# A change to a kernel

A Trainium2 kernel in Tile for eight cores. Each change is traced through the code before it is run; then its result is given, and at the end why.

## The inputs

From the reference program:

~~~python
kernel_name = 'mk_sandwich_d2_jaxref_r8_bdbc2e'
~~~

The reference program's inputs, by name, type and shape, before any split over the cores:

~~~text
L0_attn_hidden_states: bfloat16 [16, 256, 128]
L0_attn_Wq: bfloat16 [128, 128]
L0_attn_bq: bfloat16 [128]
L0_attn_Wk: bfloat16 [128, 128]
L0_attn_bk: bfloat16 [128]
L0_attn_Wv: bfloat16 [128, 128]
L0_attn_bv: bfloat16 [128]
L0_attn_Wo: bfloat16 [128, 128]
L0_attn_bo: bfloat16 [128]
L0_attn_ln_w: bfloat16 [128]
L0_attn_ln_b: bfloat16 [128]
L0_ffn_shared_w1: bfloat16 [512, 128]
L0_ffn_shared_w2: bfloat16 [128, 512]
L0_ffn_experts_w1: bfloat16 [8, 512, 128]
L0_ffn_experts_w2: bfloat16 [8, 128, 512]
L0_ffn_gate_w: bfloat16 [8, 128]
L1_attn_w_v: bfloat16 [128, 128]
L1_attn_b_v: bfloat16 [128]
L1_attn_w_wqk: bfloat16 [128, 256]
L1_attn_b_wqk: bfloat16 [256]
L1_attn_w_qk: bfloat16 [128, 256]
L1_attn_b_qk: bfloat16 [256]
L1_attn_w_out: bfloat16 [128, 128]
L1_attn_b_out: bfloat16 [128]
L1_attn_w_pos_embedding: bfloat16 [127]
L1_attn_pos_embedding: bfloat16 [511]
L1_ffn_Wr: bfloat16 [128, 16]
L1_ffn_Wg: bfloat16 [16, 128, 64]
L1_ffn_Wu: bfloat16 [16, 128, 64]
L1_ffn_Wd: bfloat16 [16, 64, 128]
L1_ffn_Sg: bfloat16 [128, 128]
L1_ffn_Su: bfloat16 [128, 128]
L1_ffn_Sd: bfloat16 [128, 128]
~~~

## The kernel

This version passes the check below.

~~~python
from itertools import zip_longest
import numpy as np
import concourse.bass as bass
import concourse.tile as tile
from concourse import mybir
F32 = mybir.dt.float32
BF = mybir.dt.bfloat16
ACT = mybir.ActivationFunctionType
OP = mybir.AluOpType
AX = mybir.AxisListType
PSUM = bass.MemoryType.PSUM
EPS = 1e-5
NB = 2
S = 256
D = 128
NH = 16
HD = 8
def input_shard_spec():
    eight = ("core_a", "core_b", "hbm")
    return {
        "L0_attn_hidden_states": (eight, None, None),
        "L0_ffn_experts_w1": (eight, None, None),
        "L0_ffn_experts_w2": (eight, None, None),
    }
def const_table():
    p = np.arange(128)
    bf = np.zeros((128, 384), np.float32)
    bf[p, p] = 1.0
    bf[0, 128:256] = 1.0
    bf[p, 256 + 127 - p] = 1.0
    words = (bf.view(np.uint32) >> 16).astype(np.uint16).view(np.float32)
    rest = np.zeros((128, 8), np.float32)
    rest[p, (p // HD) % 4] = 1.0
    rest[:, 4:6] = -0.5
    rest[:, 6] = EPS
    rest[:, 7] = EPS * EPS
    return np.concatenate([words, rest], axis=1)
class Net:
    def __init__(self, tc, ins, outs):
        self.tc, self.nc, self.outs = tc, tc.nc, outs
        self.starting, self.sides, self.rest, self.stT, self.loT = [], [], [None] * NB, [None] * NB, [None] * NB
        self.xT, self.G, self.CT, self.qk1 = [None] * NB, [None] * NB, [None] * NB, [None] * NB
        self.fill_from, self.xs, self.shift, self.fill = 3, [None] * NB, [None] * NB, []
        self.ins = {k: v[tuple(slice(None) for _ in v.shape)] for k, v in ins.items()}
    def load(self, cp):
        nc, ins = self.nc, self.ins
        t = lambda shape, dt, name: cp.tile(shape, dt, name=name)
        sync, act, gp = nc.sync, nc.scalar, nc.gpsimd
        self.x_bf = t([128, NB, 2, D], BF, "x_bf")
        xin = ins["L0_attn_hidden_states"]
        sync.dma_start(out=self.x_bf[:, 0], in_=xin[0].rearrange("(p i) d -> p i d", i=2))
        self.wqkv = t([128, 3, D], BF, "wqkv")
        self.cst = t([128, 200], F32, "cst")
        act.dma_start(out=self.cst[:], in_=nc.inline_tensor(const_table(), name="const_table")[:, :])
        self.lnwb = t([128, 2], BF, "lnwb")
        self.bqkv = t([128, 3 * D], BF, "bqkv")
        nc.vector.memset(self.bqkv[:], 0.0)
        sync.dma_start(out=self.lnwb[:, 0:1], in_=ins["L0_attn_ln_w"].unsqueeze(1))
        sync.dma_start(out=self.lnwb[:, 1:2], in_=ins["L0_attn_ln_b"].unsqueeze(1))
        for i, n in enumerate(("Wq", "Wk", "Wv")):
            sync.dma_start(out=self.wqkv[:, i], in_=ins["L0_attn_" + n][:, :])
        gp.dma_start(out=self.x_bf[:, 1], in_=xin[1].rearrange("(p i) d -> p i d", i=2))
        for i, n in enumerate(("bq", "bk", "bv")):
            sync.dma_start(out=self.bqkv[0:1, i * D:(i + 1) * D], in_=ins["L0_attn_" + n].unsqueeze(0))
        cb = self.cst[:].bitcast(BF)
        self.ident, self.row0, self.flip = cb[:, 0:128], cb[:, 128:256], cb[:, 256:384]
        self.maskf = self.cst[:, 192:196]
        self.nhalf = self.cst[:, 196:198]
        self.epsc = self.cst[:, 198:200]
        self.selm = t([128, 4, S], BF, "selm")
        gp.tensor_copy(self.selm[:], self.maskf.unsqueeze(2).broadcast_to([128, 4, S]))
        self.v1 = []
        for layer in range(2):
            row = []
            for b in range(NB):
                v = t([128, 2, NH, HD + 1], BF, f"v1_{layer}_{b}")
                gp.memset(v[:], 1.0)
                row.append(v)
            self.v1.append(row)
        self.vlh = [t([128, 2, NH, 2, HD + 1], BF, f"vlh{b}") for b in range(NB)]
        self.Cpad = [t([128, 2, 128], BF, f"Cpad{b}") for b in range(NB)]
        self.lnwbf = t([128, 2], F32, "lnwbf")
        nc.vector.tensor_copy(self.lnwbf[:], self.lnwb[:])
        self.bo = t([128, D], BF, "bo")
        sync.dma_start(out=self.bo[:], in_=ins["L0_attn_bo"].partition_broadcast(128))
        self.wo = t([128, D], BF, "wo")
        sync.dma_start(out=self.wo[:], in_=ins["L0_attn_Wo"][:, :])
        self.w1n = t([128, 2, 4, D], BF, "w1n")
        self.w2n = t([128, 2, 512], BF, "w2n")
        sync.dma_start(out=self.w1n[:, 0], in_=ins["L0_ffn_experts_w1"][0].rearrange("(p c) d -> p c d", c=4))
        sync.dma_start(out=self.w2n[:, 0], in_=ins["L0_ffn_experts_w2"][0])
        sync.dma_start(out=self.w1n[:, 1], in_=ins["L0_ffn_shared_w1"].rearrange("(p c) d -> p c d", c=4))
        sync.dma_start(out=self.w2n[:, 1], in_=ins["L0_ffn_shared_w2"][:, :])
        self.gw = t([128, D], BF, "gw")
        gp.memset(self.gw[:], 0.0)
        sync.dma_start(out=self.gw[0:8, :], in_=ins["L0_ffn_gate_w"][:, :])
        for b in range(NB):
            gp.memset(self.vlh[b][:], 0.0)
            gp.memset(self.Cpad[b][:], 0.0)
        self.selc = t([128, 8, 128], BF, "selc")
        gp.tensor_copy(self.selc[:].rearrange("p c (a f) -> p (c a) f", a=2), self.ident[:, 0:16].unsqueeze(2).broadcast_to([128, 16, 64]))
        self.wv1 = t([128, D], BF, "wv1")
        sync.dma_start(out=self.wv1[:], in_=ins["L1_attn_w_v"][:, :])
        self.wwqk = t([128, 2 * D], BF, "wwqk")
        sync.dma_start(out=self.wwqk[:], in_=ins["L1_attn_w_wqk"][:, :])
        self.wgqk = t([128, 2 * D], BF, "wgqk")
        sync.dma_start(out=self.wgqk[:], in_=ins["L1_attn_w_qk"][:, :])
        self.wout = t([128, D], BF, "wout")
        sync.dma_start(out=self.wout[:], in_=ins["L1_attn_w_out"][:, :])
        self.b1v = t([128, D], BF, "b1v")
        sync.dma_start(out=self.b1v[:], in_=ins["L1_attn_b_v"].partition_broadcast(128))
        self.b1o = t([128, D], BF, "b1o")
        sync.dma_start(out=self.b1o[:], in_=ins["L1_attn_b_out"].partition_broadcast(128))
        bq4 = t([128, 8], BF, "bq4")
        sync.dma_start(out=bq4[:, 0:2], in_=ins["L1_attn_b_wqk"].rearrange("(i p) -> p i", p=128))
        sync.dma_start(out=bq4[:, 2:4], in_=ins["L1_attn_b_qk"].rearrange("(i p) -> p i", p=128))
        sync.dma_start(out=bq4[:, 4:6], in_=ins["L1_attn_pos_embedding"][0:256].rearrange("(i p) -> p i", p=128))
        for h in range(2):
            sync.dma_start(out=bq4[h * 64:(h + 1) * 64, 6:7], in_=ins["L1_attn_w_pos_embedding"][0:64].unsqueeze(1))
        self.bq4r = bq4
        self.bq4 = t([128, 4], F32, "bq4f")
        self.posb = t([128, 3], F32, "posb")
        self.wr = t([128, 16], BF, "wr")
        sync.dma_start(out=self.wr[:], in_=ins["L1_ffn_Wr"][:, :])
        self.wg = t([128, 18, 64], BF, "wg")
        self.wu = t([128, 18, 64], BF, "wu")
        self.wd = t([128, 9, D], BF, "wd")
        for w, n, s in ((self.wg, "Wg", "Sg"), (self.wu, "Wu", "Su")):
            sync.dma_start(out=w[:, 16:18].rearrange("p a f -> p (a f)"), in_=ins["L1_ffn_" + s][:, :])
            sync.dma_start(out=w[:, 0:16], in_=ins["L1_ffn_" + n].rearrange("e d f -> d e f"))
        sync.dma_start(out=self.wd[:, 8], in_=ins["L1_ffn_Sd"][:, :])
        for h in range(2):
            sync.dma_start(out=self.wd[h * 64:(h + 1) * 64, 0:8],
                           in_=ins["L1_ffn_Wd"].rearrange("(c two) f d -> two f c d", two=2)[h])
        self.wt = [t([128, 2, 4, 128], BF, f"wt{e}") for e in range(2)]
        self.wall = t([128, 8, 2, 4, 128], BF, "wall")
        self.gwt = t([128, 8], BF, "gwt")
        self.rz = t([128, NB, 4, 32], F32, "rz")
        self.x1 = [t([128, 2, D], F32, f"xres{b}") for b in range(NB)]
    def prep_small(self):
        nc = self.nc
        ps = self.pp.tile([128, 128], BF, name="prep_ps", tag="ps1")
        nc.tensor.transpose(ps[:], self.gw[:], self.ident)
        nc.vector.tensor_copy(self.gwt[:], ps[:, 0:8])
        pf = self.pp.tile([128, 4], F32, name="flip_ps", tag="ps1")
        nc.tensor.matmul(pf[:, 0:3], self.flip, self.bq4r[:, 4:7], start=True, stop=True)
        nc.vector.tensor_copy(self.bq4[:], self.bq4r[:, 0:4])
        nc.vector.tensor_copy(self.posb[:, 0:1], pf[:, 1:2])
        nc.vector.tensor_copy(self.posb[:, 1:2], pf[:, 0:1])
        nc.vector.tensor_copy(self.posb[:, 2:3], pf[:, 2:3])
    def prep_w(self, e):
        nc = self.nc
        for half in range(2):
            ps = self.pp.tile([128, 4, 128], BF, name="prepw_ps", tag="ps1")
            for c in range(4):
                src = self.w2n[:, e].rearrange("p (q c) -> p c q", c=4)[:, c] if half else self.w1n[:, e, c]
                nc.tensor.transpose(ps[:, c], src, self.ident)
            nc.vector.tensor_copy(self.wt[e][:, half], ps[:])
    def prepare(self):
        yield 1.8
        self.prep_w(0)
        self.spread()
        yield 1.8
        self.prep_w(1)
        yield 1.8
        self.prep_small()
    def spread(self):
        with self.tc.collective(replica_groups=[list(range(8))], shared_outs=[self.wall[:]], sems=1) as cc:
            (recv,) = cc.sems
            flat = lambda a: a.rearrange("p a c q -> p (a c q)")
            cc.remote_dma_broadcast_einops(self.wall[:].rearrange("p r a c q -> p r (a c q)"), flat(self.wt[0][:]), remote_sem=recv, repeat="R p f -> S p R f")
            cc.wait_inc(recv, 16, acquire=[self.wall[:]])
    def weights(self, e, half):
        return self.wt[1][:, half] if e == 8 else self.wall[:, e, half]
    def stats(self, y, n, tag):
        nc, wp = self.nc, self.wp
        st = wp.tile([128, n, 6], F32, name="bnst", tag=tag + "st")
        mv = wp.tile([128, n, 2], F32, name="bnmv", tag=tag + "mv")
        for i in range(n):
            nc.vector.bn_stats(st[:, i], y[:, i])
        for i in range(n):
            nc.vector.bn_aggr(mv[:, i], st[:, i])
        return mv
    def rstd(self, mv, tag):
        nc, wp = self.nc, self.wp
        rs = wp.tile([128, 2], F32, name="rs", tag=tag + "rs")
        ve = wp.tile([128, 2], F32, name="ve", tag=tag + "ve")
        nc.vector.tensor_scalar(ve[:], mv[:, :, 1], EPS, None, OP.add)
        nc.gpsimd.tensor_tensor(rs[:], ve[:], self.nhalf, OP.pow)
        return rs
    def add_ln(self, b, y, x_in):
        nc, wp = self.nc, self.wp
        mv = self.stats(y, 2, "a")
        rs = self.rstd(mv, "a")
        for i in range(2):
            nc.vector.scalar_tensor_tensor(self.x1[b][:, i], y[:, i], rs[:, i:i + 1], x_in[:, i], OP.mult, OP.add)
        if self.shift[b] is None:
            self.shift[b] = wp.tile([128, 2], F32, name=f"shift{b}", bufs=1)
            nc.gpsimd.tensor_tensor(self.shift[b][:], mv[:, :, 0], rs[:], OP.mult)
        else:
            sh = wp.tile([128, 2], F32, name="sh", tag="sh")
            nc.gpsimd.tensor_tensor(sh[:], mv[:, :, 0], rs[:], OP.mult)
            nc.gpsimd.tensor_tensor(self.shift[b][:], self.shift[b][:], sh[:], OP.add)
    def ln(self, b):
        nc, wp = self.nc, self.wp
        mv = self.stats(self.x1[b], 2, "b")
        return mv, self.rstd(mv, "b")
    def attend(self, b, qT, kz, v1, bias=None, before=None, lag=3):
        nc = self.nc
        av = None
        todo = []
        state = {"first": True}
        def weigh(n):
            for kt, gp, jp, ex in todo[:n]:
                for gg in range(2):
                    for jj in range(2):
                        h = 4 * (2 * gp + gg) + 2 * jp + jj
                        for qt in range(2):
                            nc.tensor.matmul(av[:, qt, h], ex[:, gg, jj, qt * 128:(qt + 1) * 128], v1[:, kt, h],
                                             start=state["first"], stop=True, skip_group_check=True)
                            state["first"] = False
            del todo[:n]
        for c in range(8):
            kt, gp, jp = c // 4, c % 2, (c // 2) % 2
            sim = self.bp.tile([128, 2, 2, S], F32, name="sim", tag="big")
            for jj in range(2):
                for gg in range(2):
                    g, j = 2 * gp + gg, 2 * jp + jj
                    r = slice(32 * g, 32 * g + 32)
                    nc.tensor.matmul(sim[:, gg, jj], kz[r, j, kt * 128:(kt + 1) * 128], qT[r, :], start=True, stop=True)
            ex = self.wp.tile([128, 2, 2, S], BF, name="ex", tag="ex", bufs=6)
            nc.scalar.activation(ex[:], sim[:], ACT.Exp, bias=0.0 if bias is None else bias[:, kt:kt + 1])
            todo.append((kt, gp, jp, ex))
            if before is not None and c in before:
                before[c]()
            if c % 2 and c >= lag:
                if av is None:
                    av = self.pp.tile([128, 2, NH, HD + 1], F32, name="av", tag=f"ps{b}")
                weigh(2)
            yield 0.904
        self.rest[b] = lambda: (weigh(len(todo)), av)[1]
    def tick(self, dt):
        for side in self.sides:
            side[0] -= dt
        while self.sides:
            side = min(self.sides, key=lambda s: s[0])
            if side[0] > 0:
                break
            self.advance(side)
    def advance(self, side):
        with self.tc.high_priority(offset=400):
            dt = next(side[1], None)
        if dt is None:
            self.sides.remove(side)
        else:
            side[0] += dt
    def launch(self, gen):
        self.starting.append([0, gen])
    def run(self, main):
        for dt in main:
            self.tick(dt)
        for side in self.starting:
            self.sides.append(side)
            self.advance(side)
        self.starting = []
    def until(self, ready):
        while not ready():
            self.tick(max(0, min(s[0] for s in self.sides)))
    def normalise(self, av, rz, out):
        nc = self.nc
        nc.vector.reciprocal(rz, av[:, :, :, HD])
        nc.vector.tensor_tensor(out, av[:, :, :, 0:HD], rz.unsqueeze(3).broadcast_to([128, 2, NH, HD]), OP.mult)
    def transpose2(self, b, src, dst):
        nc = self.nc
        ps = self.pp.tile([128, 2, 128], BF, name="tp", tag=f"ps{b}")
        for i in range(2):
            nc.tensor.transpose(ps[:, i], src[:, i], self.ident)
        nc.vector.tensor_copy(dst, ps[:].rearrange("p i q -> p (i q)"))
    def start(self):
        nc, wp = self.nc, self.wp
        T = 4
        x = self.x_bf[:].rearrange("p b i d -> p (b i) d")
        st = wp.tile([128, T, 6], F32, name="st0", bufs=1)
        mv = wp.tile([128, T, 2], F32, name="mv0", bufs=1)
        rs = wp.tile([128, 2, T], F32, name="rs0", bufs=1)
        sd = wp.tile([128, 2, T], F32, name="sd0", bufs=1)
        dummy = wp.tile([128, 2], F32, name="dummy", bufs=1)
        nc.vector.memset(dummy[:], 0.0)
        nc.scalar.activation(dummy[:, 0:1], dummy[:, 1:2], ACT.Sqrt)
        self.L = wp.tile([128, T, D], F32, name="L", bufs=1)
        xi = wp.tile([128, T, D], BF, name="xi", bufs=1)
        self.qT0, self.kz0 = [None] * NB, [None] * NB
        def one(b):
            bs = slice(2 * b, 2 * b + 2)
            for i in (2 * b, 2 * b + 1):
                nc.vector.bn_stats(st[:, i], x[:, i])
                nc.vector.bn_aggr(mv[:, i], st[:, i])
            nc.scalar.activation(sd[:, 1, bs], mv[:, bs, 1], ACT.Sqrt, bias=self.epsc[:, 1:2], scale=1.0 + EPS)
            nc.scalar.activation(sd[:, 0, bs], mv[:, bs, 1], ACT.Sqrt, bias=self.epsc[:, 0:1])
            nc.vector.reciprocal(rs[:, 1, bs], sd[:, 1, bs])
            for i in (2 * b, 2 * b + 1):
                nc.vector.tensor_scalar(xi[:, i], x[:, i], mv[:, i, 0:1], rs[:, 1, i:i + 1], OP.subtract, OP.mult)
            yield
            xps = self.pp.tile([128, 2, 128], BF, name="xps", tag=f"ps{b}")
            for i in range(2):
                nc.tensor.transpose(xps[:, i], xi[:, 2 * b + i], self.ident)
            xT = wp.tile([128, S], BF, name="xT0")
            nc.vector.tensor_scalar(xT[:], xps[:].rearrange("p i q -> p (i q)"), self.lnwbf[:, 0:1], self.lnwbf[:, 1:2], OP.mult, OP.add)
            yield
            ss = wp.tile([128, 2, 32], F32, name="ss0")
            qk = wp.tile([128, 2, 2 * D], BF, name="qk0")
            qkv = self.bp.tile([128, 2, 512], F32, name="qkvps", tag="big")
            pss = [qkv[:, i, 0:3 * D] for i in range(2)]
            for i in range(2):
                nc.tensor.matmul(pss[i], self.row0, self.bqkv[:], start=True, stop=False)
            for i in range(2):
                nc.tensor.matmul(pss[i], xT[:, i * 128:(i + 1) * 128], self.wqkv[:].rearrange("p a d -> p (a d)"), start=False, stop=True)
            for i in range(2):
                sq = wp.tile([128, 2 * D], F32, name="sq0")
                nc.scalar.activation(sq[:], pss[i][:, 0:2 * D], ACT.Square)
                nc.vector.reduce_sum(ss[:, i], sq[:].rearrange("p (h d) -> p h d", d=HD), axis=AX.X)
            nrm = wp.tile([128, 2, 32], F32, name="nrm0")
            rn = wp.tile([128, 2, 32], F32, name="rn0")
            nc.scalar.activation(nrm[:], ss[:], ACT.Sqrt)
            nc.vector.reciprocal(rn[:], nrm[:])
            for i in range(2):
                nc.vector.scalar_tensor_tensor(qk[:, i].rearrange("p (h d) -> p h d", d=HD), rn[:, i].unsqueeze(2).broadcast_to([128, 32, HD]), 1e12,
                                               pss[i][:, 0:2 * D].rearrange("p (h d) -> p h d", d=HD), OP.min, OP.mult)
            for i in range(2):
                nc.scalar.copy(self.v1[0][b][:, i, :, 0:HD], pss[i][:, 2 * D:].rearrange("p (h d) -> p h d", d=HD))
            yield
            tps = self.pp.tile([128, 2, 2, 128], BF, name="qkT", tag=f"ps{b}")
            for a in range(2):
                for i in range(2):
                    nc.tensor.transpose(tps[:, a, i], qk[:, i, a * D:(a + 1) * D], self.ident)
            qT = wp.tile([128, S], BF, name=f"qT0_{b}", bufs=1)
            kz = wp.tile([128, 4, S], BF, name=f"kz0_{b}", bufs=1)
            nc.scalar.copy(qT[:], tps[:, 0].rearrange("p i q -> p (i q)"))
            kT = tps[:, 1].rearrange("p i q -> p (i q)")
            nc.vector.tensor_tensor(kz[:], kT.unsqueeze(1).broadcast_to([128, 4, S]), self.selm[:], OP.mult)
            self.qT0[b], self.kz0[b] = qT, kz
        for _ in zip_longest(*(one(b) for b in range(NB))):
            pass
        gp = nc.gpsimd
        nm = wp.tile([128, T], F32, name="nm0", bufs=1)
        self.Lh = wp.tile([128, T, D], BF, name="Lh", bufs=1)
        self.Ll = wp.tile([128, T, D], BF, name="Ll", bufs=1)
        nc.vector.reciprocal(rs[:, 0], sd[:, 0])
        gp.tensor_scalar(nm[:], mv[:, :, 0], -1.0, None, OP.mult)
        for i in range(T):
            gp.tensor_scalar(self.L[:, i], x[:, i], nm[:, i:i + 1], rs[:, 0, i:i + 1], OP.add, OP.mult)
            gp.tensor_tensor(self.L[:, i], self.L[:, i], self.bo[:], OP.add)
            gp.tensor_copy(self.Lh[:, i], self.L[:, i])
            gp.tensor_tensor(self.Ll[:, i], self.L[:, i], self.Lh[:, i], OP.subtract)
    def settle(self, b, stage, name):
        wp = self.wp
        yield 1.8
        av = self.rest[b]()
        st = wp.tile([128, 2, NH, HD], BF, name=f"state{name}", tag="state")
        self.normalise(av, self.rz[:, b, stage].rearrange("p (q h) -> p q h", q=2), st[:])
        yield 1.9
        sT = wp.tile([128, S], BF, name=f"stateT{name}", tag="stateT")
        self.transpose2(b, st[:].rearrange("p q h d -> p q (h d)"), sT[:])
        self.stT[b] = sT
        yield 0.7
    def l0_step(self, b, step):
        yield from self.attend(b, self.qT0[b], self.kz0[b], self.v1[0][b])
        self.launch(self.l0_after1(b) if step == 0 else self.l0_after2(b))
    def l0_after1(self, b):
        self.qT0[b] = None
        yield from self.settle(b, 0, "1")
        self.qT0[b] = self.stT[b]
    def l0_after2(self, b):
        nc = self.nc
        yield from self.settle(b, 1, "2")
        sT = self.stT[b]
        ops = self.pp.tile([128, 2, D], F32, name="ops", tag=f"ps{b}")
        for i in range(2):
            nc.tensor.matmul(ops[:, i], self.ident, self.Lh[:, 2 * b + i], start=True, stop=False)
            nc.tensor.matmul(ops[:, i], self.ident, self.Ll[:, 2 * b + i], start=False, stop=False)
            nc.tensor.matmul(ops[:, i], sT[:, i * 128:(i + 1) * 128], self.wo[:], start=False, stop=True)
        self.add_ln(b, ops, self.x_bf[:, b])
        yield from self.normed_T(b, True)
        self.l0_gate(b)
    def normed_T(self, b, split):
        nc, wp = self.nc, self.wp
        mv, rs = self.ln(b)
        hi = wp.tile([128, 2, D], BF, name="xhi", tag="xhi")
        xT = wp.tile([128, S], BF, name="xTn", tag="xTn")
        for i in range(2):
            nc.vector.tensor_scalar(hi[:, i], self.x1[b][:, i], mv[:, i, 0:1], rs[:, i:i + 1], OP.subtract, OP.mult)
        if split:
            nm = wp.tile([128, 2], F32, name="nmx", tag="nmx")
            xn = wp.tile([128, 2, D], F32, name="xn", tag="xn")
            nc.gpsimd.tensor_scalar(nm[:], mv[:, :, 0], -1.0, None, OP.mult)
            for i in range(2):
                nc.gpsimd.tensor_scalar(xn[:, i], self.x1[b][:, i], nm[:, i:i + 1], rs[:, i:i + 1], OP.add, OP.mult)
        yield 5.0 if split else 6.0
        ps = self.pp.tile([128, 2, 128], BF, name="xnps", tag=f"ps{b}")
        for i in range(2):
            nc.tensor.transpose(ps[:, i], hi[:, i], self.ident)
        if not split:
            nc.vector.tensor_copy(xT[:].rearrange("p (q i) -> p i q", i=2), ps[:])
            self.xT[b] = xT
            yield 0.7
            return
        nc.vector.tensor_copy(xT[:], ps[:].rearrange("p i q -> p (i q)"))
        self.xT[b] = xT
        lo = wp.tile([128, 2, D], BF, name="xlo", tag="xlo")
        loT = wp.tile([128, S], BF, name="xloT", tag="xloT")
        nc.vector.tensor_tensor(lo[:], xn[:], hi[:], OP.subtract)
        yield 0.9
        self.transpose2(b, lo, loT[:])
        self.loT[b] = loT
        yield 0.7
    def gate_logits(self, b, w, n):
        nc = self.nc
        ps = self.pp.tile([128, 2, n], F32, name="glps", tag=f"ps{b}")
        for i in range(2):
            for a, x in enumerate((self.xT[b], self.loT[b])):
                nc.tensor.matmul(ps[:, i], x[:, i * 128:(i + 1) * 128], w[:], start=(a == 0), stop=(a == 1))
        return ps
    def l0_gate(self, b):
        nc, wp = self.nc, self.wp
        lg = self.gate_logits(b, self.gwt, 8)
        m8 = wp.tile([128, 2, 8], F32, name="m8", tag="m8")
        mid = wp.tile([128, 2], F32, name="mid", tag="mid")
        th = wp.tile([128, 2, 8], F32, name="th8", tag="th8")
        G = wp.tile([128, 2, 8], F32, name="G", tag="G")
        for i in range(2):
            nc.vector.max(m8[:, i], lg[:, i])
        nc.vector.tensor_tensor(mid[:], m8[:, :, 0], m8[:, :, 1], OP.add)
        nc.vector.tensor_scalar(mid[:], mid[:], -0.5, None, OP.mult)
        for i in range(2):
            nc.scalar.activation(th[:, i], lg[:, i], ACT.Tanh, bias=mid[:, i:i + 1])
        nc.vector.tensor_scalar(th[:], th[:], 0.5, 0.5, OP.mult, OP.add)
        for i in range(2):
            nc.vector.scalar_tensor_tensor(G[:, i], lg[:, i], m8[:, i, 1:2], th[:, i], OP.is_ge, OP.mult)
        self.G[b] = G
    def l0_ffn(self, b):
        nc, wp = self.nc, self.wp
        xT = self.xT[b]
        acc = wp.tile([128, 2, D], F32, name="facc", tag="facc")
        todo = []
        def down(e, hs, yp):
            for i in range(2):
                for c in range(4):
                    nc.tensor.matmul(yp[:, i], hs[:, c, i * 128:(i + 1) * 128], self.weights(e, 1)[:, c], start=(c == 0), stop=(c == 3))
            if e == 8:
                nc.vector.tensor_copy(acc[:], yp[:])
            else:
                for i in range(2):
                    nc.vector.scalar_tensor_tensor(acc[:, i], yp[:, i], self.G[b][:, i, e:e + 1], acc[:, i], OP.mult, OP.add)
        for n, e in enumerate((8, 0, 1, 2, 3, 4, 5, 6, 7, None, None)):
            if e is not None:
                hp = self.fp.tile([128, 4, S], F32, name="hp", tag="hp")
                for c in range(4):
                    nc.tensor.matmul(hp[:, c], self.weights(e, 0)[:, c], xT[:], start=True, stop=True)
                hs = wp.tile([128, 4, S], BF, name="hs", tag="hs", bufs=4)
                nc.scalar.activation(hs[:], hp[:], ACT.Silu)
                todo.append((e, hs))
            if n > 1:
                yp = self.fp.tile([128, 2, D], F32, name="yp", tag="yp")
                if todo[0][0] != 8:
                    self.until(lambda: self.G[b] is not None)
                down(*todo.pop(0), yp)
            yield 1.07
        self.xT[b] = None
        self.launch(self.l1_pre(b, acc))
    def l1_pre(self, b, acc):
        nc, wp = self.nc, self.wp
        self.add_ln(b, acc, self.x1[b][:])
        yield from self.normed_T(b, False)
        xT = self.xT[b]
        v1, vlh = self.v1[1][b], self.vlh[b]
        qT, kz = [None, None], [None, None]
        for a, w in ((1, self.wwqk), (0, self.wgqk)):
            bi = 2 if a == 0 else 0
            pq = self.pp.tile([128, 2, S], F32, name="pq", tag=f"ps{b}")
            for c in (1, 0):
                nc.tensor.matmul(pq[:, c], w[:, c * D:(c + 1) * D], xT[:], start=True, stop=True)
            kb = wp.tile([128, S], BF, name="kb", tag=f"kb{a}")
            nc.vector.tensor_scalar(kb[:], pq[:, 1], self.bq4[:, bi + 1:bi + 2], None, OP.add)
            q = wp.tile([128, S], BF, name="q1", tag=f"q1{a}")
            nc.vector.tensor_scalar(q[:], pq[:, 0], self.bq4[:, bi:bi + 1], None, OP.add)
            k = wp.tile([128, 4, S], BF, name="k1", tag=f"k1{a}")
            nc.vector.tensor_tensor(k[:], kb[:].unsqueeze(1).broadcast_to([128, 4, S]), self.selm[:], OP.mult)
            qT[a], kz[a] = q, k
            if a == 1:
                yield 1.2
            if a == 1:
                vp = self.pp.tile([128, 2, D], F32, name="v1ps", tag=f"ps{b}")
                for i in range(2):
                    nc.tensor.matmul(vp[:, i], xT[:, i * 128:(i + 1) * 128], self.wv1[:], start=True, stop=True)
                for i in range(2):
                    nc.vector.tensor_tensor(v1[:, i, :, 0:HD], vp[:, i].rearrange("p (h d) -> p h d", d=HD),
                                            self.b1v[:].rearrange("p (h d) -> p h d", d=HD), OP.add)
                for hf in range(2):
                    hs = slice(hf * 64, (hf + 1) * 64)
                    nc.gpsimd.tensor_copy(vlh[hs, :, :, hf], v1[hs])
                yield 0.9
        self.qk1[b] = (qT, kz)
    def l1_attn(self, b):
        nc, wp = self.nc, self.wp
        qT, kz = self.qk1[b]
        v1, vlh = self.v1[1][b], self.vlh[b]
        exs = []
        for gp in range(2):
            sim = self.bp.tile([128, 2, 2, 4, 64], F32, name="wsim", tag="big")
            for i in range(2):
                for j in range(4):
                    for gg in range(2):
                        for hf in range(2):
                            r = slice(32 * (2 * gp + gg), 32 * (2 * gp + gg) + 32)
                            w0 = i * 128 + hf * 64
                            nc.tensor.matmul(sim[hf * 64:(hf + 1) * 64, gg, i, j], kz[1][r, j, w0:w0 + 64], qT[1][r, w0:w0 + 64],
                                             start=True, stop=True)
            ex = wp.tile([128, 2, 2, 4, 64], BF, name="wex", tag="wex")
            nc.scalar.activation(ex[:], sim[:], ACT.Exp, bias=self.posb[:, 2:3], scale=HD ** -0.5)
            exs.append(ex)
            yield 1.0
        wT = wp.tile([128, S], BF, name="wT", tag="wT")
        wst = wp.tile([128, 2, NH, HD], BF, name="wst", tag="wst")
        def weigh():
            wav = self.pp.tile([128, NH, 2, HD + 1], F32, name="wav", tag=f"ps{b}")
            for gp in range(2):
                for i in range(2):
                    for gg in range(2):
                        for j in range(4):
                            h = 4 * (2 * gp + gg) + j
                            nc.tensor.matmul(wav[64 * i:64 * i + 64, h], exs[gp][:, gg, i, j], vlh[:, i, h].rearrange("p a d -> p (a d)"),
                                             start=(gp + gg + j == 0), stop=True, skip_group_check=True)
            rzw = self.rz[:, b, 3].rearrange("p (f h) -> p h f", f=2)
            nc.vector.reciprocal(rzw, wav[:, :, :, HD])
            nc.vector.tensor_tensor(wst[:].rearrange("p f h d -> p h f d"), wav[:, :, :, 0:HD], rzw.unsqueeze(3).broadcast_to([128, NH, 2, HD]), OP.mult)
        def turn():
            wps = self.pp.tile([128, 2, 128], BF, name="wtp", tag=f"ps{b}")
            for f in range(2):
                nc.tensor.transpose(wps[:, f], wst[:, f].rearrange("p h d -> p (h d)"), self.ident)
            nc.vector.tensor_copy(wT[:].rearrange("p (i f q) -> p f i q", i=2, f=2), wps[:].rearrange("p f (i q) -> p f i q", i=2))
        yield from self.attend(b, qT[0], kz[0], v1, bias=self.posb, before={1: weigh, 4: turn}, lag=5)
        self.xT[b] = None
        self.launch(self.l1_after(b, wT))
    def l1_after(self, b, wT):
        nc, wp = self.nc, self.wp
        yield from self.settle(b, 2, "3")
        sT = self.stT[b]
        ops = self.pp.tile([128, 2, D], F32, name="ops1", tag=f"ps{b}")
        for i in range(2):
            nc.tensor.matmul(ops[:, i], self.row0, self.b1o[:], start=True, stop=False)
            for a, z in enumerate((wT, sT)):
                nc.tensor.matmul(ops[:, i], z[:].rearrange("p (q i) -> p i q", i=2)[:, i], self.wout[:], start=False, stop=(a == 1))
        self.add_ln(b, ops, self.x1[b][:])
        yield from self.normed_T(b, True)
        yield from self.l1_gate(b)
    def l1_gate(self, b):
        nc, wp = self.nc, self.wp
        lg = self.gate_logits(b, self.wr, 16)
        m8 = wp.tile([128, 2, 8], F32, name="m8b", tag="m8")
        nm = wp.tile([128, 2], F32, name="nm", tag="nm")
        th = wp.tile([128, 2, 16], F32, name="th16", tag="th16")
        zs = wp.tile([128, 2], F32, name="zs", tag="zs")
        mk = wp.tile([128, 2, 16], F32, name="mk", tag="mk")
        C = self.Cpad[b]
        for i in range(2):
            nc.vector.max(m8[:, i], lg[:, i])
        nc.vector.tensor_scalar(nm[:], m8[:, :, 0], -0.5, None, OP.mult)
        for i in range(2):
            nc.scalar.activation(th[:, i], lg[:, i], ACT.Tanh, bias=nm[:, i:i + 1], scale=0.5)
        for i in range(2):
            nc.vector.tensor_scalar(mk[:, i], lg[:, i], m8[:, i, 1:2], None, OP.is_ge)
        nc.vector.tensor_scalar(th[:], th[:], -0.5, 0.5, OP.mult, OP.add)
        nc.vector.reciprocal(th[:], th[:])
        nc.vector.tensor_scalar(th[:], th[:], -1.0, None, OP.add)
        nc.vector.reduce_sum(zs[:], th[:], axis=AX.X)
        nc.vector.tensor_tensor(mk[:], mk[:], th[:], OP.mult)
        nc.vector.reciprocal(zs[:], zs[:])
        nc.vector.tensor_tensor(C[:, :, 0:16], mk[:], zs[:].unsqueeze(2).broadcast_to([128, 2, 16]), OP.mult)
        yield 3.0
        CT = wp.tile([128, S], BF, name="CT", tag="CT")
        self.transpose2(b, C, CT[:])
        self.CT[b] = CT
    def l1_ffn(self, b, mine):
        nc, wp = self.nc, self.wp
        xT = self.xT[b]
        p = wp.tile([128, 9, S], BF, name="p1", tag="p1")
        h = wp.tile([128, 8, S], BF, name="h1", tag="h1")
        for (c0, c1) in ((8, 9), (0, 2), (2, 4), (4, 6), (6, 8)):
            n = c1 - c0
            gu = self.bp.tile([128, 2, 2, S], F32, name="gu", tag="big")
            for a, w in enumerate((self.wg, self.wu)):
                for c in range(c0, c1):
                    nc.tensor.matmul(gu[:, a, c - c0], w[:, 2 * c:2 * c + 2].rearrange("p a f -> p (a f)"), xT[:], start=True, stop=True)
            sg = wp.tile([128, 2, S], BF, name="sg", tag="sg", bufs=3)
            nc.scalar.activation(sg[:, 0:n], gu[:, 0, 0:n], ACT.Silu)
            nc.vector.tensor_tensor(p[:, c0:c1], gu[:, 1, 0:n], sg[:, 0:n], OP.mult)
            yield 0.6
        self.until(lambda: self.CT[b] is not None)
        CT = self.CT[b]
        cb = [self.bp.tile([128, 4, S], F32, name="cb", tag="big") for _ in range(2)]
        cs = wp.tile([128, 4, S], BF, name="cs", tag="cs")
        yp = self.bp.tile([128, 2, 512], F32, name="yp1", tag="big")
        def down(c, src):
            for i in range(2):
                nc.tensor.matmul(yp[:, i, 0:D], src[:, i * 128:(i + 1) * 128], self.wd[:, c], start=(c == 8), stop=(c == 7))
        for q, c in ((0, 0), (1, 0), (0, 2), (1, 2)):
            for d in range(c, c + 2):
                nc.tensor.matmul(cb[q][:, d], self.selc[:, 4 * q + d], CT[:], start=True, stop=True)
            if q:
                nc.scalar.copy(cs[:, c:c + 2], cb[q][:, c:c + 2])
        down(8, p[:, 8])
        for q, c in ((0, 0), (0, 2), (1, 0), (1, 2)):
            nc.vector.tensor_tensor(h[:, 4 * q + c:4 * q + c + 2], (cs if q else cb[0])[:, c:c + 2], p[:, 4 * q + c:4 * q + c + 2], OP.mult)
        for c in range(8):
            down(c, h[:, c])
        yp = yp[:, :, 0:D]
        mv = self.stats(yp, 2, "a")
        rs = self.rstd(mv, "a")
        yield 0.5
        t = wp.tile([128, 2, D], F32, name="lnt2", tag="lnt")
        sh = wp.tile([128, 2], F32, name="sh2", tag="sh")
        nc.gpsimd.tensor_tensor(sh[:], mv[:, :, 0], rs[:], OP.mult)
        nc.gpsimd.tensor_tensor(sh[:], self.shift[b][:], sh[:], OP.add)
        for i in range(2):
            nc.vector.scalar_tensor_tensor(t[:, i], yp[:, i], rs[:, i:i + 1], self.x1[b][:, i], OP.mult, OP.add)
        for i in range(2):
            nc.vector.tensor_scalar(mine[:, i], t[:, i], sh[:, i:i + 1], None, OP.subtract)
def kernel(tc, ins, outs):
    nc = tc.nc
    out = outs[0]
    net = Net(tc, ins, outs)
    with tc.sbuf_pool(name="const", bufs=1) as cp:
        net.load(cp)
        mine = cp.tile([128, NB, 2, D], BF, name="mine")
        every = [cp.tile([128, 8, 2 * D], BF, name=f"every{b}") for b in range(NB)]
        with tc.sbuf_pool(name="work", bufs=2) as wp, tc.psum_pool(name="ps", bufs=1) as pp:
            net.wp, net.pp = wp, pp
            order = tc.manual_schedule(engines={mybir.EngineType.PE})
            with tc.psum_pool(name="big", bufs=3) as bp:
                net.bp = bp
                order.__enter__()
                net.start()
                net.sides.append([0, net.prepare()])
                for step in range(2):
                    for b in range(NB):
                        net.until(lambda: net.qT0[b] is not None)
                        net.run(net.l0_step(b, step))
            with tc.psum_pool(name="ffn", bufs=2, reuse_waits="tile") as fp:
                net.fp = fp
                for b in range(NB):
                    net.until(lambda: net.xT[b] is not None)
                    net.run(net.l0_ffn(b))
            with tc.psum_pool(name="big1", bufs=3, reuse_waits="tile") as bp:
                net.bp = bp
                for b in range(NB):
                    net.until(lambda: net.qk1[b] is not None)
                    net.run(net.l1_attn(b))
                for b in range(NB):
                    net.until(lambda: net.xT[b] is not None)
                    net.run(net.l1_ffn(b, mine[:, b]))
                    with tc.collective(replica_groups=[list(range(8))], shared_outs=[every[b][:]], sems=1) as cc:
                        (recv,) = cc.sems
                        cc.remote_dma_broadcast_einops(every[b][:], mine[:, b].rearrange("p i d -> p (i d)"), remote_sem=recv, repeat="R p f -> S p R f")
                        cc.wait_inc(recv, 16, acquire=[every[b][:]])
                    nc.sync.dma_start(out=out[:, :, :].rearrange("(r b) (p i) d -> b p r (i d)", b=NB, i=2)[b], in_=every[b][:])
                order.__exit__(None, None, None)
~~~

## The check

Each version is built for the chip and then run in the instruction-level simulator with its race detector on. The run must end, and the outputs must be finite and agree with the reference within bounds. A version can fail by a data race, a semaphore race, a deadlock, NaN or inf, wrong values, a read of memory that it has not written, or a refusal by the build. The simulator fills memory that was never written with NaN and refuses most reads of bytes that still belong to an earlier tile. Tile gives a tile its slot at its first write; tiles of one tag take their slots in the order in which the code first writes them, while other ready work may be reordered; a deadlock over slots is found when the kernel is built. The race detector takes semaphore waits and drains, with what follows from them, as order. Queue order serves between TensorE's matmuls and transposes, except in the row-tile case below; on another engine it does not order a compute instruction's write after an earlier compute instruction's read, whatever the distance. It also counts as data races, when nothing orders them, two engines on one PSUM bank and 32-partition quadrant, reads included; two matmuls from different row tiles of one tiling mode into one bank and quadrant; and two Pool instructions in which different Q7 cores both read or both write the same 16 partitions, the cores being counted from each operand's start partition. A wait on an engine's compute instruction covers its earlier compute instructions. Most reads of SBUF or PSUM bytes last written under another tensor's name are refused, padding included.

## Change 1, to the kernel above

~~~diff
--- before.py
+++ after.py
@@ -40,7 +40,7 @@
         self.tc, self.nc, self.outs = tc, tc.nc, outs
         self.starting, self.sides, self.rest, self.stT, self.loT = [], [], [None] * NB, [None] * NB, [None] * NB
         self.xT, self.G, self.CT, self.qk1 = [None] * NB, [None] * NB, [None] * NB, [None] * NB
-        self.fill_from, self.xs, self.shift, self.fill = 3, [None] * NB, [None] * NB, []
+        self.weighed, self.shift = 0, [None] * NB
         self.ins = {k: v[tuple(slice(None) for _ in v.shape)] for k, v in ins.items()}
     def load(self, cp):
         nc, ins = self.nc, self.ins
@@ -135,6 +135,8 @@
         self.wt = [t([128, 2, 4, 128], BF, f"wt{e}") for e in range(2)]
         self.wall = t([128, 8, 2, 4, 128], BF, "wall")
         self.gwt = t([128, 8], BF, "gwt")
+        self.ones = t([128, 128], BF, "ones")
+        gp.memset(self.ones[:], 1.0)
         self.rz = t([128, NB, 4, 32], F32, "rz")
         self.x1 = [t([128, 2, D], F32, f"xres{b}") for b in range(NB)]
     def prep_small(self):
@@ -289,7 +291,7 @@
         nc.scalar.activation(dummy[:, 0:1], dummy[:, 1:2], ACT.Sqrt)
         self.L = wp.tile([128, T, D], F32, name="L", bufs=1)
         xi = wp.tile([128, T, D], BF, name="xi", bufs=1)
-        self.qT0, self.kz0 = [None] * NB, [None] * NB
+        self.qT0, self.kz0, self.q0 = [None] * NB, [None] * NB, [None] * NB
         def one(b):
             bs = slice(2 * b, 2 * b + 2)
             for i in (2 * b, 2 * b + 1):
@@ -339,6 +341,7 @@
             kT = tps[:, 1].rearrange("p i q -> p (i q)")
             nc.vector.tensor_tensor(kz[:], kT.unsqueeze(1).broadcast_to([128, 4, S]), self.selm[:], OP.mult)
             self.qT0[b], self.kz0[b] = qT, kz
+            self.q0[b] = qT
         for _ in zip_longest(*(one(b) for b in range(NB))):
             pass
         gp = nc.gpsimd
@@ -544,6 +547,7 @@
     def l1_after(self, b, wT):
         nc, wp = self.nc, self.wp
         yield from self.settle(b, 2, "3")
+        self.weighed += 1
         sT = self.stT[b]
         ops = self.pp.tile([128, 2, D], F32, name="ops1", tag=f"ps{b}")
         for i in range(2):
@@ -553,6 +557,112 @@
         self.add_ln(b, ops, self.x1[b][:])
         yield from self.normed_T(b, True)
         yield from self.l1_gate(b)
+    def check_sums(self, flag):
+        gp, wp = self.nc.gpsimd, self.wp
+        rz = self.rz[:].rearrange("p b s n -> p (b s n)")
+        n = NB * 4 * 32
+        lo = wp.tile([128, n], F32, name="in_lo", bufs=1)
+        hi = wp.tile([128, n], F32, name="in_hi", bufs=1)
+        gp.tensor_scalar(lo[:], rz, 1e-26, None, OP.is_gt)
+        gp.tensor_scalar(hi[:], rz, 1e26, None, OP.is_lt)
+        gp.tensor_tensor(lo[:], lo[:], hi[:], OP.mult)
+        while n > 1:
+            n //= 2
+            gp.tensor_tensor(lo[:, 0:n], lo[:, 0:n], lo[:, n:2 * n], OP.mult)
+        gp.tensor_copy(flag, lo[:, 0:1])
+    def count(self, flags):
+        nc, wp = self.nc, self.wp
+        ps = self.pp.tile([128, 8], F32, name="good_ps", tag="ps0")
+        nc.tensor.matmul(ps[0:1, :], self.ones[:, 0:1], flags, start=True, stop=True)
+        least = wp.tile([1, 1], mybir.dt.int32, name="least", bufs=1)
+        nc.vector.tensor_reduce(least[:], ps[0:1, :], axis=AX.X, op=OP.min)
+        return least
+    def key_rows(self):
+        nc, wp = self.nc, self.wp
+        ps = self.sp.tile([128, 4, S], F32, name="rows_ps", tag="sim")
+        dg = wp.tile([128, 3, 128], BF, name="dg", bufs=1)
+        for a in range(3):
+            nc.vector.tensor_scalar(dg[:, a], self.ident, self.posb[:, a:a + 1], None, OP.mult)
+            nc.tensor.matmul(ps[:, a, 0:128], self.ones[:], dg[:, a], start=True, stop=True)
+        self.grow = wp.tile([128, 1, S], F32, name="grow", bufs=1)
+        self.wrow = wp.tile([128, 2, S], F32, name="wrow", bufs=1)
+        for a in range(2):
+            nc.vector.tensor_copy(self.grow[:, 0, a * 128:(a + 1) * 128], ps[:, a, 0:128])
+        nc.vector.memset(self.wrow[:], -1e30)
+        for qt in range(2):
+            for hf in range(2):
+                w = 2 * qt + hf
+                nc.vector.tensor_copy(self.wrow[64 * hf:64 * hf + 64, qt, 64 * w:64 * w + 64], ps[64 * hf:64 * hf + 64, 2, 0:64])
+    def attend_max(self, b, qT, kz, v1, bias=None, scale=1.0):
+        nc, wp = self.nc, self.wp
+        av = self.pp.tile([128, 2, NH, HD + 1], F32, name="avm", tag=f"ps{b}")
+        for qt in range(2):
+            for g in range(4):
+                r = slice(32 * g, 32 * g + 32)
+                sim = self.sp.tile([128, 4, S], F32, name="simm", tag="sim")
+                for j in range(4):
+                    nc.tensor.matmul(sim[:, j], qT[r, qt * 128:(qt + 1) * 128], kz[r, j, :], start=True, stop=True)
+                z = wp.tile([128, 4, S], F32, name="zm", tag="zm")
+                if bias is None:
+                    nc.vector.tensor_copy(z[:], sim[:])
+                else:
+                    row = bias[:, min(qt, bias.shape[1] - 1)]
+                    nc.vector.scalar_tensor_tensor(z[:], sim[:], scale, row.unsqueeze(1).broadcast_to([128, 4, S]), OP.mult, OP.add)
+                nm = wp.tile([128, 4], F32, name="nmm", tag="nmm")
+                nc.vector.reduce_max(nm[:], z[:], axis=AX.X)
+                nc.vector.tensor_scalar(nm[:], nm[:], -1.0, None, OP.mult)
+                ex = wp.tile([128, 4, S], BF, name="exm", tag="exm")
+                for j in range(4):
+                    nc.scalar.activation(ex[:, j], z[:, j], ACT.Exp, bias=nm[:, j:j + 1])
+                pt = self.sp.tile([128, 4, 2, 128], BF, name="exps", tag="ext")
+                for j in range(4):
+                    for kt in range(2):
+                        nc.tensor.transpose(pt[:, j, kt], ex[:, j, kt * 128:(kt + 1) * 128], self.ident)
+                exT = wp.tile([128, 4, 2, 128], BF, name="exTm", tag="exTm")
+                nc.vector.tensor_copy(exT[:], pt[:])
+                for j in range(4):
+                    for kt in range(2):
+                        nc.tensor.matmul(av[:, qt, 4 * g + j], exT[:, j, kt], v1[:, kt, 4 * g + j], start=(kt == 0), stop=(kt == 1),
+                                         skip_group_check=True)
+        return av
+    def window_max(self, b):
+        wp = self.wp
+        qT, kz = self.qk1[b]
+        av = self.attend_max(b, qT[1], kz[1], self.v1[1][b], self.wrow, HD ** -0.5)
+        wst = wp.tile([128, 2, NH, HD], BF, name="wstm", tag="wstm")
+        self.normalise(av, self.rz[:, b, 3].rearrange("p (q h) -> p q h", q=2), wst[:])
+        wT = wp.tile([128, S], BF, name="wTm", tag="wTm")
+        self.transpose2(b, wst[:].rearrange("p q h d -> p q (h d)"), wT[:])
+        return wT
+    def again(self, mine):
+        tc = self.tc
+        self.xT, self.G, self.CT, self.qk1 = [None] * NB, [None] * NB, [None] * NB, [None] * NB
+        self.shift = [None] * NB
+        drain = lambda: self.until(lambda: not self.sides)
+        with tc.psum_pool(name="safe0", bufs=2) as self.sp:
+            self.key_rows()
+            for b in range(NB):
+                for after, qT in ((self.l0_after1, self.q0[b]), (self.l0_after2, None)):
+                    av = self.attend_max(b, qT or self.stT[b], self.kz0[b], self.v1[0][b])
+                    self.rest[b] = lambda av=av: av
+                    for _ in after(b):
+                        pass
+        with tc.psum_pool(name="safef", bufs=2) as self.fp:
+            for b in range(NB):
+                self.run(self.l0_ffn(b))
+            drain()
+        with tc.psum_pool(name="safe1", bufs=2) as self.sp:
+            for b in range(NB):
+                wT = self.window_max(b)
+                qT, kz = self.qk1[b]
+                av = self.attend_max(b, qT[0], kz[0], self.v1[1][b], self.grow)
+                self.rest[b] = lambda av=av: av
+                for _ in self.l1_after(b, wT):
+                    pass
+        with tc.psum_pool(name="safeg", bufs=3) as self.bp:
+            for b in range(NB):
+                self.run(self.l1_ffn(b, mine[b]))
+            drain()
     def l1_gate(self, b):
         nc, wp = self.nc, self.wp
         lg = self.gate_logits(b, self.wr, 16)
@@ -631,8 +741,16 @@
     net = Net(tc, ins, outs)
     with tc.sbuf_pool(name="const", bufs=1) as cp:
         net.load(cp)
-        mine = cp.tile([128, NB, 2, D], BF, name="mine")
-        every = [cp.tile([128, 8, 2 * D], BF, name=f"every{b}") for b in range(NB)]
+        width = [2 * D + 2, 2 * D]
+        packed = [cp.tile([128, width[b]], BF, name=f"mine{b}") for b in range(NB)]
+        mine = [packed[b][:, 0:2 * D].rearrange("p (i d) -> p i d", i=2) for b in range(NB)]
+        every = [cp.tile([128, 8, width[b]], BF, name=f"every{b}") for b in range(NB)]
+        def send(b):
+            with tc.collective(replica_groups=[list(range(8))], shared_outs=[every[b][:]], sems=1) as cc:
+                (recv,) = cc.sems
+                cc.remote_dma_broadcast_einops(every[b][:], packed[b][:], remote_sem=recv, repeat="R p f -> S p R f")
+                cc.wait_inc(recv, 16, acquire=[every[b][:]])
+            nc.sync.dma_start(out=out[:, :, :].rearrange("(r b) (p i) d -> b p r (i d)", b=NB, i=2)[b], in_=every[b][:, :, 0:2 * D])
         with tc.sbuf_pool(name="work", bufs=2) as wp, tc.psum_pool(name="ps", bufs=1) as pp:
             net.wp, net.pp = wp, pp
             order = tc.manual_schedule(engines={mybir.EngineType.PE})
@@ -657,10 +775,16 @@
                     net.run(net.l1_attn(b))
                 for b in range(NB):
                     net.until(lambda: net.xT[b] is not None)
-                    net.run(net.l1_ffn(b, mine[:, b]))
-                    with tc.collective(replica_groups=[list(range(8))], shared_outs=[every[b][:]], sems=1) as cc:
-                        (recv,) = cc.sems
-                        cc.remote_dma_broadcast_einops(every[b][:], mine[:, b].rearrange("p i d -> p (i d)"), remote_sem=recv, repeat="R p f -> S p R f")
-                        cc.wait_inc(recv, 16, acquire=[every[b][:]])
-                    nc.sync.dma_start(out=out[:, :, :].rearrange("(r b) (p i) d -> b p r (i d)", b=NB, i=2)[b], in_=every[b][:])
+                    net.run(net.l1_ffn(b, mine[b]))
+                    if b == 0:
+                        net.until(lambda: net.weighed == NB)
+                        net.check_sums(packed[0][:, 2 * D:2 * D + 1])
+                    nc.vector.memset(mine[b], 0.0)
+                    send(b)
+                least = net.count(every[0][:, :, 2 * D])
                 order.__exit__(None, None, None)
+            worst = nc.values_load(least[0:1, 0:1], min_val=0, max_val=128)
+            with tc.If(worst < 1000):
+                net.again(mine)
+                for b in range(NB):
+                    send(b)
~~~

### Trace

1. The hunks, in order.
   - `__init__` drops `fill_from`, `xs` and `fill`, and adds `weighed`.
   - `load` adds `ones` [128,128] BF, filled by a Pool memset.
   - `start` keeps `q0[b] = qT`.
   - `l1_after` counts `weighed`.
   - New methods: `check_sums` (Pool, `rz` to one flag column), `count` (PSUM tag `ps0`, int32 `least`), `key_rows`, `attend_max`, `window_max`, `again` (pools `safe0`, `safef`, `safe1`, `safeg`).
   - `kernel` replaces `mine` by `packed[b]`, of width `[2 * D + 2, 2 * D]`, i.e. 258 and 256, and `every[b]` grows to match.
   - `send(b)` broadcasts `packed[b][:]`. A memset zeroes `mine[b]` before the first send. `count`, `values_load` and `tc.If(worst < 1000)` lead to `again` and two further sends.

2. Removed names: `self.fill_from, self.xs` and `self.fill` have no other use in the printed code. `self.shift` stays initialised. Nothing is lost.

3. Is `rz` whole when `check_sums` reads it? `rz` is [128, 2, 4, 32]. Stages 0, 1 and 2 are written by `settle` through `normalise` (2 x 16 = 32 values), and stage 3 by `weigh` in `l1_attn`. `net.until(lambda: net.weighed == NB)` runs the side generators past both stage-2 settles first. All 256 values exist. The halving loop goes n = 128, 64, ..., 1 and leaves `lo[:, 0:1]`. Each Pool operand starts at partition 0, and Tile adds the waits between the in-place steps. The flag lands in column 256 of `packed[0]`, and nowhere else.

4. PSUM space in the fallback: `ps0` and `ps1` take 2 banks. `safe0` and `safe1` use `sim` (4 KiB, 2 banks) x 2 and `ext` (2 KiB) x 2, so 6. `safef` uses `hp` 2 x 2 and `yp` 1 x 2, so 6. `safeg` uses `big` 2 x 3, so 6. Each totals 8, the number of banks. `big1` is closed before the If, as `worst = ...` stands at the outer indentation.

5. Do the `attend_max` accumulations survive bank-wide bit clears? The Trainium skill's PSUM page says that `first_mm` clears bits over the whole bank and the written quadrants, but leaves data. For head 0, `kt=0` starts and `kt=1` adds at once; head 1's start clears bits only after that. Both matmuls of a head wait on the same `exT`, so neither becomes ready alone. The sums hold.

6. The manual PE order ends before the If. Could `ops[:, 1]` with start=True pass `ops[:, 0]`'s last matmul, whose `sT` is late? `ops` takes tag `ps{b}`, one slot, which frees only when `transpose2` has copied its PSUM into `sT`. So `sT` is ready when the first `ops` matmul may start. `gate_logits` waits likewise on the `lo` copy for `loT`. Closed by the single slot.

7. Row tiles: within one `sim` tile all four matmuls use the same `r`. The next `g` takes another slot, or the same one after the vector read, so different row tiles do not meet in one bank.

8. Values of the fallback: `key_rows` forms `ones.T @ diag(posb)`, which gives `posb` along the free dimension. `grow` joins halves 0 and 1. `wrow` holds -1e30 except at `[64*hf:64*hf+64, qt, 64*w:64*w+64]` with w = 2*qt + hf; for qt = 1, hf = 1 that is columns 192 to 255. Queries sit on partitions as qt*128 + p, which agrees with the windows. `wT` comes out in natural token order, as `turn` also leaves it. `x1`, `shift`, `G`, `CT` and `qk1` are formed afresh, while `Lh`, `Ll`, `kz0`, `q0`, `wall` and `x_bf` are still held in one-slot tiles.

9. Is the zeroed first output harmful? `worst` is a count of at most 128, so `worst < 1000` always holds. `again` rewrites `mine[b]` through `l1_ffn`, and `send` runs again for both batches. The zero memset makes the fallback the sole source of the result; it does not itself spoil the final output.

10. `drain` with no sides: `ready()` is tested before `min`, so it ends. `l0_ffn` launches `l1_pre`, which `run` adds to `sides`, and the drain then finishes it.

11. Operands of `count`: `every[0][:, :, 2 * D]` is [128, 8] with a step of 258 elements, a legal moving read. The output is [1, 8] on partition 0. `least` is a 4-byte int32 in SBUF, read from one PSUM input.

12. The wider tile: who writes each column of `packed[0]`? `l1_ffn` writes `mine[0]`, columns 0 to 255. `nc.vector.memset(mine[b], 0.0)` writes the same 0 to 255, since `mine[b]` is `packed[b][:, 0:2 * D]`. `check_sums(packed[0][:, 2 * D:2 * D + 1])` writes column 256. The width is 258, so column 257 is left.

13. Does any other line write column 257? `packed` is local to `kernel` and is passed on only through `mine` and that one-column slice. No memset of `packed[0][:]` stands anywhere. `again` writes only `mine`.

14. Who reads it? `cc.remote_dma_broadcast_einops(every[b][:], packed[b][:], ...)` reads all 258 columns of all 128 partitions for b = 0. So two bytes per partition are read that were never written; the simulator holds NaN there. They would then spread into column 257 of all eight rows of `every[0]`. The consumers skip that column: the output DMA takes `0:2 * D` and `count` takes `2 * D`. Whether a DMA of such bytes is refused, or merely copied, decides the run; the check names a read of unwritten memory as a failure, without an exception for transfers. `packed[1]` has width 256 and is fully written.

15. The second sends: `shared_outs` and `acquire` name `every[b]`, and Tile tracks the earlier output DMA and `count` as readers. How collectives behave inside an If is not printed.

16. Weighing: the arithmetic and bank use of the fallback hold up. The one definite fault is column 257 of `packed[0]`, read on every schedule by the first `send(0)` before any later risk. The forecast is a refusal of that read of unwritten memory. What remains in favour of a pass is that the column reaches no output.

Verdict before the run: it reads memory that it has not written, or goes out of bounds (chance of passing: 30 in 100).

### Result

The version read memory that it had not written, or went out of bounds.

~~~text
concourse.bass_interp.WorkerFailure: Worker process crashed during simulation: 1 (exit code 1), 2 (exit code 1), 7 (exit code 1)
Worker 1 raised RuntimeError: Attempt to read data for sbuf tensor mine0_190 (id: 48) accessed memory that's partially uninitialized
(The other workers' errors are in this exception's `raised`, and on stderr.)
~~~

## Trying a fix

Steps 12 to 14 found it: `mine0_190` is `packed[0]`, 258 columns wide, and its column 257 is never written before `send(0)` reads `packed[b][:]`. A repair can write that column before the broadcast. `packed[1]`, 256 wide, has no such gap.

~~~diff
--- before.py
+++ after.py
@@ -745,4 +745,5 @@
         packed = [cp.tile([128, width[b]], BF, name=f"mine{b}") for b in range(NB)]
         mine = [packed[b][:, 0:2 * D].rearrange("p (i d) -> p i d", i=2) for b in range(NB)]
+        nc.gpsimd.memset(packed[0][:, 2 * D:width[0]], 0.0)
         every = [cp.tile([128, 8, width[b]], BF, name=f"every{b}") for b in range(NB)]
         def send(b):
~~~

The Pool memset writes columns 256 and 257 once; `check_sums` later overwrites 256, and Tile orders both writes before the broadcast. Both sends then read written bytes only. No tile is added, so the space totals stay. The remaining risk is what the stop hid: the sends inside the If, the cross-core reuse of `every[b]`, and the values of the fallback, which the trace found sound. Chance of passing: 77 in 100.

The patched version passed the check.

The pass confirms that column 257 of `packed[0]` was the only gap the check stopped at, and that the sends inside the If and the fallback pass it; the patched version was not run on a chip. The added memset only quieted the check, as no consumer takes column 257. No part of the change or overlap is visibly given up; its write of column 256 is redundant. `packed[1]` needs nothing.

## Why change 1 failed

The deciding rule is in the check's text: a version fails by a read of memory it has not written, and it makes no exception for a transfer. Before the change the broadcast sent `mine[:, b]`, exactly the 256 columns per batch that `l1_ffn` writes. By the code, a chip would only copy stray bytes: the output DMA takes `0:2 * D` and `count` takes `2 * D` (not run).

The trace in hindsight. The forecast before the run was right, and steps 12 to 14 decide it. The result settles step 14's doubt whether such a transfer is refused "or merely copied": the run stopped.

Step 15 leaves collectives inside an If open. The patched version keeps those second sends and passes, so that doubt is settled for the check.

To carry over. When a change widens a tile that is sent whole, such as by flag or padding columns, list the writer of each added column before the first transfer; a DMA of one unwritten column fails this check even if no consumer uses it.
